# A change to a kernel

A Trainium2 kernel in raw Bass. Each change is traced through the code before it is run; then its result is given, and at the end why.

## The inputs

The reference program's inputs, by name, type and shape:

~~~text
x: float32 [16, 256, 512]
ctx_2048: float32 [16, 256, 512]
L0_attn_Wq: float32 [512, 512]
L0_attn_bq: float32 [512]
L0_attn_Wk: float32 [512, 512]
L0_attn_bk: float32 [512]
L0_attn_Wv: float32 [512, 512]
L0_attn_bv: float32 [512]
L0_attn_Wo: float32 [512, 512]
L0_attn_bo: float32 [512]
L0_attn_slopes: float32 [16]
L0_xattn_ssm_kernel: float32 [32, 512]
L0_xattn_D: float32 [32]
L0_ffn_router_gate: float32 [8, 512]
L0_ffn_expert_gate_up: float32 [8, 512, 512]
L0_ffn_expert_down: float32 [8, 256, 512]
~~~

## The kernel

This version passes the check below. Parts that the changes do not touch are left out, as marked.

~~~python
from contextlib import ExitStack
import concourse.bass as bass
from concourse import mybir
F32 = mybir.dt.float32
F32R = mybir.dt.float32r
BF16 = mybir.dt.bfloat16
I32 = mybir.dt.int32
U32 = mybir.dt.uint32
ALU = mybir.AluOpType
ACT = mybir.ActivationFunctionType
AX_X = mybir.AxisListType.X
P = 128
# ... lines 13 to 17 left out
def wait_apart(engine, semaphore, value, passed):
    engine.wait_ge(semaphore, value)
    engine.sem_inc(passed, 1)
def reciprocal_sqrt(pool, out, variance, var_eps, scratch, step, count, done, passed):
    pool.tensor_scalar(var_eps, variance, EPS, None, ALU.add).then_inc(step, 1)
    wait_apart(pool, step, count + 1, passed)
    pool.tensor_scalar(out.bitcast(I32), var_eps.bitcast(I32), -0.5, RSQRT_MAGIC, ALU.mult, ALU.add).then_inc(step, 1)
    n = 2
    for i in range(NEWTON_STEPS):
        wait_apart(pool, step, count + n, passed)
        pool.tensor_tensor(scratch, var_eps, out, ALU.mult).then_inc(step, 1)
        wait_apart(pool, step, count + (n + 1), passed)
        pool.tensor_tensor(scratch, scratch, out, ALU.mult).then_inc(step, 1)
        wait_apart(pool, step, count + (n + 2), passed)
        pool.tensor_scalar(scratch, scratch, -0.5, 1.5, ALU.mult, ALU.add).then_inc(step, 1)
        wait_apart(pool, step, count + (n + 3), passed)
        last = pool.tensor_tensor(out, out, scratch, ALU.mult)
        n += 4
        if i < NEWTON_STEPS - 1:
            last.then_inc(step, 1)
    last.then_inc(done, 1)
def build_decoder(nc, x, ctx_t, wq_t, bq, wk_t, bk, wv_t, bv, wo_t, bo, slopes,
                  ssm_kernel, ssm_d, router_t, gate_up, down, out):
    B, T, E = x.shape
    H = slopes.shape[0]
    DH = E // H
    TT = T // P
    EC = E // P
    NT = B * TT
    HPC = P // DH
    Q_SCALE = DH ** -0.5
    SH = ssm_kernel.shape[0]
    SD = T // SH
    NE = router_t.shape[1]
    FI = down.shape[1]
    assert TT == 2 and EC == 4 and HPC == 4 and H == 16 and SD == 8 and B % 2 == 0
    x_tiles = x.rearrange("b (t p) e -> p (b t) e", p=P)
    out_tiles = out.rearrange("b (t p) e -> p (b t) e", p=P)
    with ExitStack() as whole:
        def sem(name):
            return whole.enter_context(nc.semaphore(name))
        def sbuf(name, shape, dt=F32, scope=whole):
            return scope.enter_context(nc.sbuf_tensor(name, shape, dt))
        def psum(name, shape, scope):
            return scope.enter_context(nc.psum_tensor(name, shape, F32))
        passed = sem("passed")
        ident = sbuf("ident", [P, P])
        all_stats = sbuf("all_stats", [P, NT, 6])
        all_moments = sbuf("all_moments", [P, NT, 2])
        all_rstd = sbuf("all_rstd", [P, NT])
        var_eps = sbuf("var_eps", [P, NT])
# ... lines 69 to 76 stand in the diff
            x_res = sbuf("x_res", [P, NT, E], scope=later)
            ctx_g = sbuf("ctx_g", [P, EC, GB * T], scope=later)
        x1_load = [sem(f"x1_load{g}") for g in range(2)]
        ctx_load = sem("ctx_load")
        x1_rstd = sem("x1_rstd")
        ctx_view = ctx_t.rearrange("(m p) n -> p m n", p=P)
        x1_rows = nc.dram_tensor("x1_rows", [B * T, E], F32)
        x1_tiles = x1_rows.rearrange("(n p) e -> p n e", p=P)
        kernel_pad = nc.dram_tensor("kernel_pad", [SH, P + E], F32)
        N_TOK = B * T
        TOP = 2
        N_TILES = TOP * N_TOK // P + NE
        TOKEN, BACK, SCORE, PAIR_ROW = 0, 1, 2, 4
        NO_ROW = 1.0e6
        TABLE_ROWS = NE * N_TOK + NE * P
        row_table = nc.dram_tensor("row_table", [TABLE_ROWS, PAIR_ROW], F32)
        xn_rows = nc.dram_tensor("xn_rows", [N_TOK, E], F32)
        with ExitStack() as scope:
            def sb(name, shape, dt=F32):
                return sbuf(name, shape, dt, scope)
            WEIGHT_BUFS = 2
            wq, wk, wv = [[sb(f"{name}_{part}", [P, EC, E], F32R) for part in ("hi", "lo")]
                          for name in ("wq", "wk", "wv")]
            xn_t = [sb(f"xn_t_{part}", [P, EC, T], F32R) for part in ("hi", "lo")]
            w_in = [sb(f"w_in{i}", [P, 2, E]) for i in range(WEIGHT_BUFS)]
            q_hi, q_lo, k_hi, k_lo = [sb(name, [P, EC, T], F32R) for name in ("q_hi", "q_lo", "k_hi", "k_lo")]
            x_in = [sb(f"x_in{i}", [P, TT, E]) for i in range(2)]
            xn = sb("xn", [P, TT, E])
            free_rows = sb("free_rows", [P, TABLE_ROWS // P, PAIR_ROW])
            x1_stats_of = sb("x1_stats_of", [P, TT, 6])
            x1_moments_of = sb("x1_moments_of", [P, TT, 2])
            stats = sb("stats", [P, TT, 6])
            moments = sb("moments", [P, TT, 2])
            rstd = sb("rstd", [P, TT])
            x_mid = [sb(f"x_mid{i}", [P, TT, E]) for i in range(2)]
            wo = [sb(f"wo_{part}", [P, EC, E], F32R) for part in ("hi", "lo")]
            bq_col = sb("bq_col", [P, EC])
            bk_col = sb("bk_col", [P, EC])
            bv_row = sb("bv_row", [P, E])
            bo_row = sb("bo_row", [P, E])
            slope_row = sb("slope_row", [P, H])
            slope_scaled = sb("slope_scaled", [P, H])
            dist_i = sb("dist_i", [P, T + P], I32)
            dist = sb("dist", [P, T + P])
            dist_neg = sb("dist_neg", [P, T + P])
            alibi = [sb(f"alibi{i}", [P, T + P]) for i in range(2)]
# ... lines 123 to 253 left out
            def _(pool):
                pool.memset(ident[:], 0.0).then_inc(consts, 1)
                pool.wait_ge(consts, 1)
                pool.affine_select(out=ident[:], in_=ident[:], compare_op=ALU.not_equal, fill=1.0, base=0,
# ... lines 258 to 307 left out
            def _(pe):
                def x_transposes(k, par, bank_read, read):
                    b = batch(k, par)
                    pe.wait_ge(xn_ready, b * TT + TT)
                    for half in range(2):
                        if bank_read is not None:
                            pe.wait_ge(bank_read, read + half)
                        for c in range(2):
                            for tt in range(TT):
                                e = 2 * half + c
                                last = pe.transpose(ps_proj[:, half, c * T + tt * P:c * T + tt * P + P],
                                                    xn[:, tt, e * P:e * P + P], ident[:])
# ... lines 320 to 348 left out
                def o_transposes(k, par, v_read):
                    pe.wait_ge(o_kept, batch(k, par) * TT + TT)
                    for half in range(2):
                        if v_read is not None:
                            pe.wait_ge(v_kept, v_read + half)
                        for c in range(2):
                            for tt in range(TT):
                                e = 2 * half + c
                                last = pe.transpose(ps_proj[:, half, c * T + tt * P:c * T + tt * P + P],
                                                    o_norm[:, tt, e * P:e * P + P], ident[:])
# ... lines 359 to 376 left out
                def probs_transposes(k, par, h):
# ... lines 378 to 380 left out
                    for jt in range(TT):
                        for tt in range(TT):
                            last = pe.transpose(ps_probs_t[h % 2][:, jt, tt * P:tt * P + P],
                                                probs[h % 2][:, tt, jt * P:jt * P + P], ident[:])
# ... lines 385 to 446 left out
            def _(dve):
# ... lines 448 to 455 left out
                def normalise(k, par, tt):
                    dve.wait_ge(rstd_ready, batch(k, par) + 1)
                    dve.tensor_scalar(xn[:, tt, :], x_in[par][:, tt, :], moments[:, tt, 0:1], rstd[:, tt:tt + 1],
                                      ALU.subtract, ALU.mult).then_inc(xn_ready, 1)
                def keep_t_lo(k, par, to, kept):
                    for half in range(2):
                        dve.wait_ge(kept, batch(k, par) * 4 + (2 * half + 1))
                        dve.tensor_tensor(to[1][:, 2 * half:2 * half + 2, :],
                                          ps_proj[:, half, :].rearrange("p (c t) -> p c t", t=T),
                                          to[0][:, 2 * half:2 * half + 2, :], ALU.subtract).then_inc(kept, 1)
                def keep_q_lo(k, par, half):
                    n = batch(k, par) * (2 * EC) + half * 4
                    for c in range(2):
                        f = 2 * half + c
                        dve.wait_ge(q_kept, n + (2 + c))
                        dve.scalar_tensor_tensor(q_lo[:, f, :], ps_proj[:, half, c * T:c * T + T], bq_col[:, f:f + 1],
                                                 q_hi[:, f, :], ALU.add, ALU.subtract).then_inc(q_kept, 1)
                def keep_k_lo(k, par, half):
                    n = batch(k, par) * (2 * EC) + half * 4
                    for c in range(2):
                        f = 2 * half + c
                        dve.wait_ge(k_kept, n + (2 + c))
                        dve.scalar_tensor_tensor(k_lo[:, f, :], ps_proj[:, half, c * T:c * T + T], bk_col[:, f:f + 1],
                                                 k_hi[:, f, :], ALU.add, ALU.subtract).then_inc(k_kept, 1)
# ... lines 480 to 573 left out
                def split_lo(n):
                    w, half = halves[n]
                    dve.wait_ge(w_hi_ready, n + 1)
                    dve.tensor_tensor(w[1][:, 2 * half:2 * half + 2, :], w_in[n % WEIGHT_BUFS][:],
                                      w[0][:, 2 * half:2 * half + 2, :], ALU.subtract).then_inc(w_ready, 1)
# ... lines 579 to 619 left out
            def _(act):
                def keep_t_hi(k, par, to, done, kept):
                    for half in range(2):
# ... lines 623 to 625 left out
                        act.activation(to[0][:, 2 * half:2 * half + 2, :], ps_proj[:, half, :], ACT.Copy)\
# ... lines 627 to 659 left out
                def keep_probs_t(k, par, h):
# ... lines 661 to 664 left out
                    act.activation(probs_t[h % 2][:], ps_probs_t[h % 2][:], ACT.Copy).then_inc(probs_t_kept[h % 2], 1)
# ... lines 666 to 692 left out
                def split_hi(n):
                    w, half = halves[n]
                    act.wait_ge(w_load[n % WEIGHT_BUFS], n // WEIGHT_BUFS * 16 + 16)
                    act.activation(w[0][:, 2 * half:2 * half + 2, :], w_in[n % WEIGHT_BUFS][:], ACT.Copy)\
# ... lines 697 to 717 left out
        TAP_BUFS = 4
# ... lines 719 to 724 left out
        with ExitStack() as scope:
            def sb(name, shape, dt=F32):
                return sbuf(name, shape, dt, scope)
# ... lines 728 to 752 left out
            Y_START, PRODS_START, XT_START, X2_START = TAP_BUFS, 2, 2, 8
# ... lines 754 to 762 left out
            def _(sp):
                for g in range(2):
# ... lines 765 to 767 left out
                    with sp.Fori(0, SH // TAP_BUFS) as k:
                        for r in range(TAP_BUFS):
                            sp.wait_ge(y_ready, k * TAP_BUFS + (g * SH + r + 1 - TAP_BUFS + Y_START))
# ... lines 771 to 773 left out
            def _(pool):
                def form_pairs(g, k, par):
                    pool.wait_ge(y_ready, k * 2 + (g * SH + par + 1 - 2 + Y_START))
# ... lines 777 to 802 left out
            def _(pe):
                pe.sem_inc(y_ready, Y_START)
                pe.sem_inc(c_xt_done, XT_DONE_START)
                def x_transposes(g, k, par):
# ... lines 807 to 809 left out
                    for c in range(EC):
                        for tt in range(TT):
                            last = pe.transpose(ps_y[par][:, c, tt * P:tt * P + P], xn_g[par][:, tt, c * P:c * P + P],
                                                ident[:])
# ... lines 814 to 826 left out
                for g in range(2):
# ... lines 828 to 837 left out
                    for t in range(GT):
                        bank = ps_y[t % 8 // EC][:, t % EC, :]
                        pe.wait_ge(x2_ready, g * GT + t + 1 - 8 + X2_START)
                        for c in range(EC):
                            last = pe.transpose(bank[:, c * P:c * P + P], q_g[:, c, t * P:t * P + P], ident[:])
                        last.then_inc(zt_done, 1)
            @block.scalar
            def _(act):
                act.sem_inc(c_xt_kept, XT_START)
                for g in range(2):
                    with act.Fori(0, GB // 2) as k:
                        for par in range(2):
# ... lines 850 to 853 left out
                            act.activation(q_g[:, :, ds(k * (2 * T) + par * T, T)], ps_y[par][:, :, 0:T], ACT.Copy)\
# ... lines 855 to 858 left out
            def _(dve):
                dve.sem_inc(prods_ready, PRODS_START)
                dve.sem_inc(x2_ready, X2_START)
                dve.sem_inc(z_ready, Z_START)
                def row(tile, t):
                    return tile[:, ds(t, 1), :].rearrange("p o e -> p (o e)")
                def normalise(g, k, par):
                    n = k * 2 + (par + g * GB)
                    dve.wait_ge(c_xt_done, n + (1 - 2 + XT_DONE_START))
                    for tt in range(TT):
                        t = n * TT + tt
                        dve.tensor_scalar(xn_g[par][:, tt, :], row(x_res, t), all_moments[:, ds(t, 1), 0], all_rstd[:, ds(t, 1)],
                                          ALU.subtract, ALU.mult).then_inc(c_xn, 1)
                def multiply(g, k, par):
                    h, own = k * 2 + (par + g * SH), k * 2 + par
                    dve.wait_ge(y_ready, h + (1 + Y_START))
# ... lines 875 to 926 left out
        BUFS = 4
        AHEAD = 3
        FC = FI // P
        ROUTE_OPS = 24
        assert NE == 8 and N_TILES % RING == 0 and N_BATCHES % 2 == 0 and ROUNDS >= 2 and RING == 2 * BUFS
        with ExitStack() as scope:
            def sb(name, shape, dt=F32):
                return sbuf(name, shape, dt, scope)
            w_gu_lo = sb("w_gu_lo", [P, NE, EC, 2 * FI], F32R)
# ... lines 936 to 940 left out
            def sb_in(part, name, shape, dt=F32):
                return sbuf(name, shape, dt, part)
            with ExitStack() as routing:
                xn_c = [sb_in(routing, f"xn_c{i}", [P, E]) for i in range(2 * BATCH)]
                w_half = [sb_in(routing, f"w_half{i}", [P, 2, 2 * FI]) for i in range(2)]
# ... lines 946 to 978 left out
                tile_start = sb_in(routing, "tile_start", [P, N_TILES])
            with ExitStack() as tiling:
                pair_row = [sb_in(tiling, f"pair_row{i}", [P, PAIR_ROW]) for i in range(RING)]
                take = [sb_in(tiling, f"take{i}", [P, 1], U32) for i in range(RING)]
                back = [sb_in(tiling, f"back{i}", [P, 1], U32) for i in range(RING)]
                srow = [sb_in(tiling, f"srow{i}", [P, E]) for i in range(BUFS)]
                st = [[sb_in(tiling, f"st_{part}{i}", [P, EC, P], F32R) for part in ("hi", "lo")] for i in range(2)]
                silu_g = [sb_in(tiling, f"silu_g{i}", [P, FI]) for i in range(2)]
                hidden = [sb_in(tiling, f"hidden{i}", [P, FI]) for i in range(2)]
                hidden_t = [sb_in(tiling, f"hidden_t{i}", [P, FC, P]) for i in range(2)]
                y_row = [sb_in(tiling, f"y_row{i}", [P, E]) for i in range(BUFS)]
            ps_x = psum("ps_x", [P, 2, E], scope)
            ps_gu = psum("ps_gu", [P, 2, 2 * FI], scope)
            ps_ht = psum("ps_ht", [P, E], scope)
            ps_down = psum("ps_down", [P, 2, E], scope)
            ps_count = psum("ps_count", [P, E], scope)
            ps_logit = [ps_gu[:, i, :] for i in range(2)]
            ps_rank = ps_ht
            router_load = sem("router_load")
            w_load = sem("w_load")
            w_half_load = [sem(f"w_half_load{i}") for i in range(2)]
            w_gu_hi_ready = sem("w_gu_hi_ready")
            w_gu_ready = [sem(f"w_gu_ready{i}") for i in range(2)]
            m_consts = sem("m_consts")
            m_rstd_step = sem("m_rstd_step")
            m_rstd = sem("m_rstd")
            m_stats = sem("m_stats")
            m_moments = sem("m_moments")
            n_ready = sem("n_ready")
            n_stored = [sem(f"n_stored{i}") for i in range(2 * BATCH)]
            nt_done = sem("nt_done")
            nt_kept = sem("nt_kept")
            logits_done = sem("logits_done")
            logits_read = sem("logits_read")
            const_step = sem("const_step")
            route = sem("route")
            gap_ready = sem("gap_ready")
            ratio_ready = sem("ratio_ready")
            chosen_ready = sem("chosen_ready")
            ranked = sem("ranked")
            pair_rows_ready = sem("pair_rows_ready")
            pairs_scattered = [sem(f"pairs_scattered{i}") for i in range(2)]
            summed = sem("summed")
            counted = sem("counted")
            list_step = sem("list_step")
            tiles_known = sem("tiles_known")
            pair_load = [sem(f"pair_load{i}") for i in range(RING)]
# ... lines 1026 to 1032 stand in the diff
            ht_done = sem("ht_done")
            ht_kept = sem("ht_kept")
            down_done = sem("down_done")
# ... lines 1036 to 1042 stand in the diff
            assert NT == NE * BATCH and 2 * FI == E
            def row(tile, t):
                return tile[:, ds(t, 1), :].rearrange("p o e -> p (o e)")
            def first_round(k):
                return isinstance(k, int) and k == 0
            def rounds(eng, n, per_round, emit):
                for k in (0, None, n - 1):
                    if k is None and n == 2:
                        pass
                    elif k is None:
                        with eng.Fori(1, n - 1) as k:
                            for r in range(per_round):
                                emit(k, r, False)
                    else:
                        for r in range(per_round):
                            emit(k, r, k == n - 1)
            def route_steps(eng, emit):
                rounds(eng, ROUNDS, 2, lambda k, par, last: emit(k, par, last and par == 1))
            def batch_after(k, par):
                return (k, 1) if par == 0 else (k + 1, 0)
            def batch_before(k, par):
                return (k, 0) if par == 1 else (k - 1, 1)
            def batch_no(k, par):
                return k * 2 + par
            def tile_steps(eng, emit):
                rounds(eng, N_TILES // RING, RING, emit)
            def at(kk, r, ahead=0):
                return (kk + 1, r + ahead - RING) if r + ahead >= RING else (kk, r + ahead)
            def exists(last, r, ahead):
                return not (last and r + ahead >= RING)
            def tile_no(kk, r):
                return kk * RING + r
            def split_lo(eng, half, e):
                lo, hi = [w[:, ds(e, 1), 2 * half:2 * half + 2, :].rearrange("p o c f -> p (o c) f")
                          for w in (w_gu_lo, w_gu_hi)]
                eng.tensor_tensor(lo, w_half[half][:], hi, ALU.subtract).then_inc(w_gu_ready[half], 1)
            def turn(kk, r):
                return kk * (RING // BUFS) + r // BUFS
            block = scope.enter_context(nc.Block())
            @block.sync
            def _(sp):
                sp.dma_start(w_router[:], router_t.rearrange("(c p) n -> p c n", p=P)).then_inc(router_load, 16)
                for e in range(NE):
                    sp.wait_ge(n_ready, e * (NT // NE) + 1)
                    if e:
                        sp.wait_ge(x2_stored, e * 16)
                    tiles = slice(e * (NT // X2_STORES), (e + 1) * (NT // X2_STORES))
                    sp.dma_start(out_tiles[:, tiles, :], x_res[:, tiles, :]).then_inc(x2_stored, 16)
                    sp.dma_start(w_down[:, e, :, :], down[e].rearrange("(c p) n -> p c n", p=P)).then_inc(w_load, 16)
# ... lines 1092 to 1101 left out
                def load_pairs(kk, r, last):
                    n = tile_no(kk, r)
                    if not first_round(kk):
                        wait_apart(sp, y_ready, n + 1 - RING + Y_START, passed)
# ... lines 1106 to 1109 left out
                for i in range(BUFS):
                    sp.wait_ge(y_scattered[i], N_TILES // BUFS * 16)
            @block.gpsimd
            def _(pool):
# ... lines 1114 to 1140 left out
                def route_step(k, par, last):
                    if not (first_round(k) and par == 0):
# ... lines 1143 to 1149 left out
                def gather(kk, r):
                    n = tile_no(kk, r)
                    wait_apart(pool, take_ready, n + 1, passed)
                    if not (first_round(kk) and r < BUFS):
                        wait_apart(pool, st_done, n + 1 - BUFS, passed)
                    pool.indirect_dma_start(
                        out=srow[r % BUFS][:], out_offset=None, in_=xn_rows[:, :],
                        in_offset=bass.IndirectOffsetOnAxis(ap=take[r][:, 0:1], axis=0), bounds_check=N_TOK - 1,
                        oob_is_err=False).then_inc(row_load[r % BUFS], 16)
                def tile_step(kk, r, last):
                    if exists(last, r, AHEAD):
                        gather(*at(kk, r, AHEAD))
                    wait_apart(pool, y_ready, tile_no(kk, r) + 1 + Y_START, passed)
                    if not (first_round(kk) and r == 0):
                        wait_apart(pool, y_scattered[(r - 1) % BUFS], turn(kk, r - 1) * 16 + 16, passed)
                    pool.indirect_dma_start(
                        out=out_rows, out_offset=bass.IndirectOffsetOnAxis(ap=back[r][:, 0:1], axis=0),
                        in_=y_row[r % BUFS][:], in_offset=None, bounds_check=N_TOK - 1,
                        oob_is_err=False, compute_op=ALU.add).then_inc(y_scattered[r % BUFS], 16)
# ... lines 1169 to 1174 left out
            @block.tensor
            def _(pe):
                pe.sem_inc(down_done, DOWN_START)
                def n_transposes(k, par, i):
                    t = batch_no(k, par) * BATCH + i
                    pe.wait_ge(n_ready, t + 1)
                    pe.wait_ge(nt_kept, t + 1 - 2 + NT_START)
                    for c in range(EC):
                        last = pe.transpose(ps_x[:, i % 2, c * P:c * P + P], xn_c[par * BATCH + i][:, c * P:c * P + P],
                                            ident[:])
                    last.then_inc(nt_done, 1)
                def logits(k, par, i):
                    t = batch_no(k, par) * BATCH + i
                    pe.wait_ge(nt_kept, t + 1 + NT_START)
                    if i == 0 and not first_round(k):
                        pe.wait_ge(logits_read, batch_no(k, par) - 1)
                    for c in range(EC):
                        last = pe.matmul(ps_logit[par][:, i * NE:i * NE + NE], xt_c[i % 2][:, c, :], w_router[:, c, :],
                                         start=(c == 0), stop=(c == EC - 1))
                    if i == BATCH - 1:
                        last.then_inc(logits_done, 1)
                def rank(k, par):
                    pe.wait_ge(chosen_ready, batch_no(k, par) + 1)
                    cols = BATCH * NE
                    pe.matmul(ps_rank[:, 0:cols], before_b[:], chosen_b[:, :, :], start=True, stop=False)
                    for d in range(1, BATCH):
                        pe.matmul(ps_rank[:, d * NE:cols], ones_b[:], chosen_b[:, 0:BATCH - d, :], start=False, stop=False)
                    pe.matmul(ps_rank[:, 0:cols], ones_b[:], lane_sum_b[:].unsqueeze(1).to_broadcast([P, BATCH, NE]),
                              start=False, stop=True).then_inc(ranked, 1)
                def route_step(k, par, last):
                    for i in range(BATCH):
                        if i + 1 < BATCH:
                            n_transposes(k, par, i + 1)
                        elif not last:
                            n_transposes(*batch_after(k, par), 0)
                        logits(k, par, i)
                        if i == 1 and not (first_round(k) and par == 0):
                            rank(*batch_before(k, par))
                    if last:
                        rank(k, par)
                pe.wait_ge(router_load, 16)
                pe.wait_ge(m_consts, 14)
                n_transposes(0, 0, 0)
                route_steps(pe, route_step)
                pe.wait_ge(summed, N_BATCHES)
                pe.matmul(ps_count[:, 0:NE], ones_b[:], lane_sum_b[:], start=True, stop=True).then_inc(counted, 1)
# ... lines 1221 to 1235 stand in the diff
                            last = pe.matmul(ps_gu[:, r % 2, :], st[r % 2][x_part][:, c, :],
                                             w_gu[w_part][:, ds(e, 1), c, :].rearrange("p o f -> p (o f)"),
                                             start=(c == 0 and w_part == x_part == 0), stop=(c == EC - 1 and x_part == 1))
                    last.then_inc(gu_done, 1)
                def h_transposes(kk, r):
                    n = tile_no(kk, r)
                    pe.wait_ge(hidden_ready, n + 1 + HIDDEN_START)
                    pe.wait_ge(ht_kept, n + KEPT_START)
                    for c in range(FC):
                        last = pe.transpose(ps_ht[:, c * P:c * P + P], hidden[r % 2][:, c * P:c * P + P], ident[:])
                    last.then_inc(ht_done, 1)
                def down_rows(kk, r, e):
                    n = tile_no(kk, r)
                    pe.wait_ge(ht_kept, n + 1 + KEPT_START)
                    pe.wait_ge(y_ready, n + 1 - 2 + Y_START)
                    for c in range(FC):
                        last = pe.matmul(ps_down[:, r % 2, :], hidden_t[r % 2][:, c, :],
                                         w_down[:, ds(e, 1), c, :].rearrange("p o f -> p (o f)"),
                                         start=(c == 0), stop=(c == FC - 1))
                    last.then_inc(down_done, 1)
                def tile_step(kk, r, last):
                    e = expert(kk, r)
                    if exists(last, r, 1):
                        e_next = expert(*at(kk, r, 1))
                    if exists(last, r, 2):
                        s_transposes(*at(kk, r, 2))
                    h_transposes(kk, r)
                    if exists(last, r, 1):
                        gate_and_up(*at(kk, r, 1), e_next)
                    down_rows(kk, r, e)
                pe.wait_ge(w_load, 16 * NE)
                for half in range(2):
                    pe.wait_ge(w_gu_ready[half], NE)
                pe.wait_ge(tiles_known, 1)
                s_transposes(0, 0)
                s_transposes(0, 1)
                gate_and_up(0, 0, expert(0, 0))
                tile_steps(pe, tile_step)
            @block.scalar
# ... lines 1275 to 1281 stand in the diff
                        act.wait_ge(w_half_load[half], e * 16 + 16)
                        act.activation(w_gu_hi[:, ds(e, 1), 2 * half:2 * half + 2, :].rearrange("p o c f -> p (o c) f"),
                                       w_half[half][:], ACT.Copy).then_inc(w_gu_hi_ready, 1)
                def score_ratio(k, par):
                    act.wait_ge(gap_ready, batch_no(k, par) + 1)
                    act.activation(ratio[par][:], ratio[par][:], ACT.Exp).then_inc(ratio_ready, 1)
                def route_step(k, par, last):
                    for i in range(BATCH):
                        t = batch_no(k, par) * BATCH + i
                        buf = par * BATCH + i
                        act.wait_ge(n_ready, t + 1)
                        if not first_round(k):
                            act.wait_ge(n_stored[buf], k * 16)
                        act.dma_start(xn_view[:, ds(t, 1), :], xn_c[buf][:].unsqueeze(1)).then_inc(n_stored[buf], 16)
                        act.wait_ge(nt_done, t + 1)
                        act.activation(xt_c[i % 2][:], ps_x[:, i % 2, :], ACT.Copy).then_inc(nt_kept, 1)
                        if i == 1 and not (first_round(k) and par == 0):
                            score_ratio(*batch_before(k, par))
                    if not first_round(k):
                        split_hi(batch_no(k - 1, par))
                    if last:
                        score_ratio(k, par)
                        split_hi(NE - 2)
                        split_hi(NE - 1)
# ... lines 1306 to 1312 stand in the diff
                    act.wait_ge(hidden_ready, n + 1 - 2 + HIDDEN_START)
                    act.activation(silu_g[r % 2][:], ps_gu[:, r % 2, 0:FI], ACT.Silu).then_inc(silu_ready, 1)
                def weigh(kk, r):
                    n = tile_no(kk, r)
                    act.wait_ge(down_done, n + 1 + DOWN_START)
                    if not (first_round(kk) and r < BUFS):
                        act.wait_ge(y_scattered[r % BUFS], turn(kk, r) * 16)
                    act.activation(y_row[r % BUFS][:], ps_down[:, r % 2, :], ACT.Copy,
                                   scale=pair_row[r][:, SCORE:SCORE + 1]).then_inc(y_ready, 1)
                def tile_step(kk, r, last):
                    if exists(last, r, 2):
                        keep_st(*at(kk, r, 2))
                    if exists(last, r, 1):
                        silu_of(*at(kk, r, 1))
                    weigh(kk, r)
                keep_st(0, 0)
                keep_st(0, 1)
                silu_of(0, 0)
                tile_steps(act, tile_step)
            @block.vector
# ... lines 1333 to 1338 stand in the diff
                        buf = par * BATCH + i
                        if not first_round(k):
                            dve.wait_ge(nt_done, t + 1 - 2 * BATCH)
                            dve.wait_ge(n_stored[buf], k * 16)
                        dve.tensor_scalar(xn_c[buf][:], row(x_res, t), all_moments[:, ds(t, 1), 0], all_rstd[:, ds(t, 1)],
                                          ALU.subtract, ALU.mult).then_inc(n_ready, 1)
                def route_batch(k, par):
                    b = batch_no(k, par)
                    steps = [0]
                    def chain(instruction):
                        steps[0] += 1
                        instruction.then_inc(route, 1)
                        wait_apart(dve, route, b * ROUTE_OPS + steps[0], passed)
                    def by_token(tile):
                        return tile[:].unsqueeze(2).to_broadcast([P, BATCH, NE])
                    logit = ps_logit[par][:, 0:BATCH * NE].rearrange("p (t n) -> p t n", n=NE)
                    numbers = backward[:].unsqueeze(1).to_broadcast([P, BATCH, NE])
                    wait_apart(dve, logits_done, b + 1, passed)
                    for s, values in enumerate((logit, rest[:])):
                        chain(dve.tensor_reduce(best[s][:], values, AX_X, ALU.max))
                        chain(dve.tensor_tensor(is_best[:], values, by_token(best[s]), ALU.is_equal))
                        chain(dve.tensor_tensor(is_best[:], is_best[:], numbers, ALU.mult))
                        chain(dve.tensor_reduce(which[:], is_best[:], AX_X, ALU.max))
                        chain(dve.tensor_tensor(one_hot[:, :, s, :], numbers, by_token(which), ALU.is_equal))
                        if s == 0:
                            chain(dve.scalar_tensor_tensor(rest[:], one_hot[:, :, 0, :], -3.0e38, logit, ALU.mult, ALU.add))
                            dve.sem_inc(logits_read, 1)
                    dve.tensor_tensor(chosen_b[:], one_hot[:, :, 0, :], one_hot[:, :, 1, :], ALU.add).then_inc(chosen_ready, 1)
                    dve.tensor_tensor(ratio[par][:], best[1][:], best[0][:], ALU.subtract).then_inc(gap_ready, 1)
                    if not first_round(k):
                        wait_apart(dve, pairs_scattered[par], k * (BATCH * TOP * 16), passed)
                    def run(instruction):
                        steps[0] += 1
                        instruction.then_inc(route, 1)
                        return steps[0]
                    def need(operation):
                        wait_apart(dve, route, b * ROUTE_OPS + operation, passed)
                    run(dve.tensor_copy(pair_rows[par][:, :, :, 0:2], pair[:, ds(b * BATCH, BATCH), :, :]))
                    wait_apart(dve, ratio_ready, b + 1, passed)
                    added = run(dve.tensor_scalar(ratio_sum[:], ratio[par][:], 1.0, None, ALU.add))
                    wait_apart(dve, ranked, b + 1, passed)
                    placed = run(dve.tensor_tensor(place[:], ps_rank[:, 0:BATCH * NE].rearrange("p (t n) -> p t n", n=NE),
                                                   first_row[:].unsqueeze(1).to_broadcast([P, BATCH, NE]), ALU.add))
                    need(added)
                    first_score = run(dve.reciprocal(pair_rows[par][:, :, 0, SCORE], ratio_sum[:]))
                    need(placed)
                    for s in range(TOP):
# ... lines 1386 to 1397 left out
                    dve.sem_inc(pair_rows_ready, 1)
                    need(in_all)
                    need(run(dve.tensor_copy(lane_sum_b[:], lane_sum[:])))
                    dve.sem_inc(summed, 1)
                    assert steps[0] <= ROUTE_OPS
                    dve.sem_inc(route, ROUTE_OPS - steps[0])
                def route_step(k, par, last):
# ... lines 1405 to 1407 left out
                    if not (first_round(k) and par == 0):
# ... lines 1409 to 1418 left out
                        dve.bn_aggr(all_moments[:, t - 1, :], all_stats[:, t - 1, :]).then_inc(m_moments, 1)
                dve.wait_ge(m_consts, 14)
                for n, (to, of) in enumerate(((backward, backward_i), (first_row, first_row_i), (pair, pair_i),
                                              (tile_iota, tile_iota_i))):
                    dve.tensor_copy(to[:], of[:]).then_inc(const_step, 1)
                dve.wait_ge(const_step, 4)
                dve.wait_ge(m_rstd, 1)
                rounds(dve, ROUNDS, 2, route_step)
                step = [0]
                def chain(instruction):
                    step[0] += 1
                    instruction.then_inc(list_step, 1)
                    dve.wait_ge(list_step, step[0])
                dve.wait_ge(counted, 1)
                chain(dve.tensor_scalar(tiles_i[:], ps_count[:, 0:NE], float(P - 1), None, ALU.add))
                chain(dve.tensor_scalar(tiles_i[:], tiles_i[:], 7, None, ALU.arith_shift_right))
                chain(dve.tensor_copy(tiles_f[:], tiles_i[:]))
                chain(dve.tensor_tensor_scan(tile_end[:], ones_f[:], tiles_f[:], 0.0, ALU.mult, ALU.add))
                chain(dve.tensor_tensor(tile_past[:], tile_iota[:].unsqueeze(2).to_broadcast([P, N_TILES, NE]),
                                        tile_end[:].unsqueeze(1).to_broadcast([P, N_TILES, NE]), ALU.is_ge))
                chain(dve.tensor_reduce(tile_expert[:], tile_past[:], AX_X, ALU.add))
                chain(dve.tensor_tensor(tile_past[:], tile_past[:], tiles_f[:].unsqueeze(1).to_broadcast([P, N_TILES, NE]),
                                        ALU.mult))
                chain(dve.tensor_reduce(tile_start[:], tile_past[:], AX_X, ALU.add))
                chain(dve.tensor_tensor(tile_iota[:], tile_iota[:], tile_start[:], ALU.subtract))
                chain(dve.tensor_scalar(tile_iota[:], tile_iota[:], float(P), None, ALU.mult))
                chain(dve.scalar_tensor_tensor(tile_start[:], tile_expert[:], float(N_TOK), tile_iota[:], ALU.mult, ALU.add))
                chain(dve.tensor_copy(tile_row_i[:], tile_start[:]))
                chain(dve.tensor_scalar(tile_expert[:], tile_expert[:], float(NE - 1), None, ALU.min))
                dve.tensor_copy(tile_expert_i[:], tile_expert[:]).then_inc(tiles_known, 1)
                dve.wait_ge(w_gu_hi_ready, 2 * NE - 1)
                split_lo(dve, 0, NE - 1)
                def read_pairs(kk, r):
                    n = tile_no(kk, r)
                    dve.wait_ge(pair_load[r], kk * 16 + 16)
                    if not first_round(kk):
                        dve.wait_ge(y_scattered[r % BUFS], turn(kk, r) * 16 - 16)
                    dve.tensor_copy(take[r][:], pair_row[r][:, TOKEN:TOKEN + 1])
                    dve.tensor_copy(back[r][:], pair_row[r][:, BACK:BACK + 1]).then_inc(take_ready, 1)
                def keep_ht(kk, r):
                    n = tile_no(kk, r)
                    dve.wait_ge(ht_done, n + 1)
                    dve.wait_ge(down_done, n + 1 - 2 + DOWN_START)
                    dve.tensor_copy(hidden_t[r % 2][:].rearrange("p c t -> p (c t)"), ps_ht[:, 0:FI]).then_inc(ht_kept, 1)
                def gated(kk, r):
                    dve.wait_ge(silu_ready, tile_no(kk, r) + 1)
# ... lines 1465 to 1473 stand in the diff
                    keep_ht(kk, r)
                    if exists(last, r, AHEAD + 1):
                        read_pairs(*at(kk, r, AHEAD + 1))
                    if exists(last, r, 1):
                        gated(*at(kk, r, 1))
                for r in range(AHEAD + 1):
                    read_pairs(0, r)
                keep_st_lo(0, 0)
                keep_st_lo(0, 1)
                gated(0, 0)
                tile_steps(dve, tile_step)
def kernel(x, ctx_2048, L0_attn_Wq, L0_attn_bq, L0_attn_Wk, L0_attn_bk, L0_attn_Wv, L0_attn_bv,
           L0_attn_Wo, L0_attn_bo, L0_attn_slopes, L0_xattn_ssm_kernel, L0_xattn_D,
           L0_ffn_router_gate, L0_ffn_expert_gate_up, L0_ffn_expert_down):
    import numpy as np
    import concourse.bacc as bacc
    from concourse.bass_utils import run_bass_kernel_spmd
    B, T, E = x.shape
    n_experts, _, two_f = L0_ffn_expert_gate_up.shape
    laid_out = {
        "x": x,
        "ctx_t": np.transpose(ctx_2048, (2, 0, 1)).reshape(E // P, P, B * T)[:, ::-1].reshape(E, B * T),
        "wq_t": np.transpose(L0_attn_Wq), "bq": np.transpose(np.reshape(L0_attn_bq, (E // P, P))),
        "wk_t": np.transpose(L0_attn_Wk), "bk": np.transpose(np.reshape(L0_attn_bk, (E // P, P))),
        "wv_t": np.transpose(L0_attn_Wv), "bv": L0_attn_bv,
        "wo_t": np.transpose(L0_attn_Wo), "bo": L0_attn_bo,
        "slopes": L0_attn_slopes,
        "ssm_kernel": L0_xattn_ssm_kernel, "ssm_d": L0_xattn_D,
        "router_t": np.transpose(L0_ffn_router_gate),
        "gate_up": np.transpose(np.reshape(L0_ffn_expert_gate_up, (n_experts, E, two_f // 2, 2)), (0, 1, 3, 2)),
        "down": L0_ffn_expert_down,
    }
    nc = bacc.Bacc("TRN2", target_bir_lowering=False, num_devices=1)
    arrays, args = {}, []
    for name, a in laid_out.items():
        a = np.ascontiguousarray(a)
        arrays[f"in_{name}"] = a
        args.append(nc.dram_tensor(f"in_{name}", a.shape, mybir.dt.from_np(a.dtype), kind="ExternalInput").ap())
    args.append(nc.dram_tensor("out", (B, T, E), F32, kind="ExternalOutput").ap())
    build_decoder(nc, *args)
    r = run_bass_kernel_spmd(nc, [arrays], core_ids=[0])
    return r.results[0]["out"]
~~~

## The check

Each version is built for the chip and then run in the instruction-level simulator with its race detector on. The run must end, and the outputs must be finite and agree with the reference within bounds. A version can fail by a data race, a semaphore race, a deadlock, NaN or inf, wrong values, a read of memory that it has not written, or a refusal by the build. The simulator fills memory that was never written with NaN and refuses most reads of bytes that still belong to an earlier tile. The race detector takes semaphore waits and drains, with what follows from them, as order. Queue order serves between TensorE's matmuls and transposes, except in the row-tile case below; on another engine it does not order a compute instruction's write after an earlier compute instruction's read, whatever the distance. It also counts as data races, when nothing orders them, two engines on one PSUM bank and 32-partition quadrant, reads included; two matmuls from different row tiles of one tiling mode into one bank and quadrant; and two Pool instructions in which different Q7 cores both read or both write the same 16 partitions, the cores being counted from each operand's start partition. A wait on an engine's compute instruction covers its earlier compute instructions. Most reads of SBUF or PSUM bytes last written under another tensor's name are refused, padding included.

## Change 1, to the kernel above

~~~diff
--- before.py
+++ after.py
@@ -69,8 +69,6 @@
         newton = sbuf("newton", [P, NT])
         GB = B // 2
         GT = GB * TT
-        NE = router_t.shape[1]
-        FI = down.shape[1]
         with ExitStack() as last_of_all:
             w_gu_hi = sbuf("w_gu_hi", [P, NE, EC, 2 * FI], F32R, scope=last_of_all)
         with ExitStack() as later:
@@ -1026,7 +1024,8 @@
             take_ready = sem("take_ready")
             row_load = [sem(f"row_load{i}") for i in range(BUFS)]
             st_done = sem("st_done")
-            st_kept = sem("st_kept")
+            st_hi_kept = sem("st_hi_kept")
+            st_lo_kept = sem("st_lo_kept")
             gu_done = sem("gu_done")
             silu_ready = sem("silu_ready")
             hidden_ready = sem("hidden_ready")
@@ -1036,7 +1035,7 @@
             y_ready = sem("y_row_ready")
             y_scattered = [sem(f"y_scattered{i}") for i in range(BUFS)]
             x2_stored = sem("x2_stored")
-            NT_START, HIDDEN_START, DOWN_START, Y_START, KEPT_START = 2, 2, 2, 2, 1
+            NT_START, ST_LO_START, HIDDEN_START, DOWN_START, Y_START, KEPT_START = 2, 2, 2, 2, 2, 1
             xn_view = xn_rows.rearrange("(t p) e -> p t e", p=P)
             out_rows = out.rearrange("b t e -> (b t) e")
             X2_STORES = NE
@@ -1221,15 +1220,15 @@
                 def s_transposes(kk, r):
                     n = tile_no(kk, r)
                     pe.wait_ge(row_load[r % BUFS], turn(kk, r) * 16 + 16)
-                    pe.wait_ge(st_kept, n * 2 + KEPT_START)
+                    pe.wait_ge(st_lo_kept, n + 1 - 2 + ST_LO_START)
                     for c in range(EC):
-                        last = pe.transpose(ps_x[:, 0, c * P:c * P + P], srow[r % BUFS][:, c * P:c * P + P], ident[:])
+                        last = pe.transpose(ps_x[:, r % 2, c * P:c * P + P], srow[r % BUFS][:, c * P:c * P + P], ident[:])
                     last.then_inc(st_done, 1)
                 def expert(kk, r):
                     return pe.value_load(tile_expert_i[0:1, ds(tile_no(kk, r), 1)], min_val=0, max_val=NE - 1)
                 def gate_and_up(kk, r, e):
                     n = tile_no(kk, r)
-                    pe.wait_ge(st_kept, n * 2 + 2 + KEPT_START)
+                    pe.wait_ge(st_lo_kept, n + 1 + ST_LO_START)
                     pe.wait_ge(hidden_ready, n + 1 - 2 + HIDDEN_START)
                     for c in range(EC):
                         for x_part, w_part in ((0, 0), (0, 1), (1, 0)):
@@ -1275,7 +1274,6 @@
             def _(act):
                 act.sem_inc(nt_kept, NT_START)
                 act.sem_inc(y_ready, Y_START)
-                act.sem_inc(st_kept, KEPT_START)
                 def split_hi(e):
                     act.wait_ge(x2_stored, e * 16 + 16)
                     for half in range(2):
@@ -1306,7 +1304,7 @@
                 route_steps(act, route_step)
                 def keep_st(kk, r):
                     act.wait_ge(st_done, tile_no(kk, r) + 1)
-                    act.activation(st[r % 2][0][:], ps_x[:, 0, :], ACT.Copy).then_inc(st_kept, 1)
+                    act.activation(st[r % 2][0][:], ps_x[:, r % 2, :], ACT.Copy).then_inc(st_hi_kept, 1)
                 def silu_of(kk, r):
                     n = tile_no(kk, r)
                     act.wait_ge(gu_done, n + 1)
@@ -1333,6 +1331,7 @@
             def _(dve):
                 dve.sem_inc(hidden_ready, HIDDEN_START)
                 dve.sem_inc(ht_kept, KEPT_START)
+                dve.sem_inc(st_lo_kept, ST_LO_START)
                 def n_rows(k, par):
                     for i in range(BATCH):
                         t = batch_no(k, par) * BATCH + i
@@ -1465,9 +1464,9 @@
                     dve.tensor_tensor(hidden[r % 2][:], ps_gu[:, r % 2, FI:2 * FI], silu_g[r % 2][:], ALU.mult)\
                        .then_inc(hidden_ready, 1)
                 def keep_st_lo(kk, r):
-                    dve.wait_ge(st_kept, tile_no(kk, r) * 2 + 1 + KEPT_START)
-                    dve.tensor_tensor(st[r % 2][1][:].rearrange("p c t -> p (c t)"), ps_x[:, 0, :],
-                                      st[r % 2][0][:].rearrange("p c t -> p (c t)"), ALU.subtract).then_inc(st_kept, 1)
+                    dve.wait_ge(st_hi_kept, tile_no(kk, r) + 1)
+                    dve.tensor_tensor(st[r % 2][1][:].rearrange("p c t -> p (c t)"), ps_x[:, r % 2, :],
+                                      st[r % 2][0][:].rearrange("p c t -> p (c t)"), ALU.subtract).then_inc(st_lo_kept, 1)
                 def tile_step(kk, r, last):
                     if exists(last, r, 2):
                         keep_st_lo(*at(kk, r, 2))
~~~

### Trace

1. The hunks, in order.
 - Removes a second `NE = router_t.shape[1]` and `FI = down.shape[1]`.
 - Replaces semaphore `st_kept` by `st_hi_kept` and `st_lo_kept`.
 - Adds `ST_LO_START` = 2 to the constants tuple.
 - `s_transposes`: new wait on `st_lo_kept`; output moves from `ps_x[:, 0, ...]` to `ps_x[:, r % 2, ...]`. `gate_and_up`: wait moves to `st_lo_kept`.
 - ACT: drops `act.sem_inc(st_kept, KEPT_START)`.
 - `keep_st`: reads `ps_x[:, r % 2, :]`, increments `st_hi_kept`.
 - DVE: adds `dve.sem_inc(st_lo_kept, ST_LO_START)`.
 - `keep_st_lo`: waits `st_hi_kept`, reads `ps_x[:, r % 2, :]`, increments `st_lo_kept`.

2. Names. Does `w_gu_hi = sbuf("w_gu_hi", [P, NE, EC, 2 * FI], ...)` still find `NE` and `FI`? Both are assigned at the top of `build_decoder`, right after `SD = T // SH`, from the same expressions. The deleted lines were duplicates. The tuple has six names and the values 2, 2, 2, 2, 2, 1, so `KEPT_START` stays 1, as `ht_kept` needs. Every printed use of `st_kept` is replaced; the left-out parts cannot be searched.

3. Semaphore count. One is added net. The Trainium skill gives 256 per NeuronCore; the total cannot be formed because declarations are left out. The printed last phase has about 50, so nothing points to the limit.

4. PSUM geometry. `ps_x` is `[P, 2, E]` with E = 512 (EC = 4, P = 128), so each half is 512 × 4 = 2048 bytes. The last-phase PSUM tensors take 2 + 2 + 1 + 2 + 1 = 8 banks of 2 KiB, all whole banks. Index `r % 2` therefore picks one whole bank, and a transpose writes columns `c*128..c*128+127` for c = 0..3 inside it. Since RING == 2 * BUFS = 8, n = kk*8 + r has the parity of r, and `at()` keeps that parity when it wraps (r = 6, ahead 2 gives kk + 1, r = 0). The producer and both consumers of a tile use the same parity.

5. Write after read on a `ps_x` bank. `s_transposes` waits `st_lo_kept >= n + 1 - 2 + 2` = n + 1. With start 2, that asks for n - 1 finished lo parts, tiles 0..n-2.
 - n = 0: needs 1, value 2, passes.
 - n = 1: needs 2, passes; it writes bank 1, not bank 0.
 - n = 2: needs 3, so lo(0) is done; bank 0 was last read by hi(0) and lo(0).
 - n = 11: needs 12, so lo(0)..lo(9); bank 1 was last used by tile 9.
 - Last tile n = N_TILES - 1: lo(N_TILES - 3) is done, the last user of that bank.
 Does this also cover ACT's read? lo(n-2) waits `st_hi_kept >= (n-2) + 1`, with no start value and one increment per hi, so hi(n-2) has completed. The PE write follows both reads.

6. Could two engines now be in one bank at once? ACT's hi(n) waits `st_done >= n + 1`, so it follows the transposes of tile n. DVE's lo(n) waits hi(n), so the two readers are serial. The new overlap is PE writing n + 1 while ACT or DVE reads n, or ACT reading n + 1 while DVE reads n: these are different banks, and the PSUM rule asks for separation by bank and quadrant only. No conflict.

7. Entry into bank 1 from routing. `n_transposes` used `ps_x[:, i % 2, ...]`, and ACT copied it out under `nt_kept`. Is ACT's last copy finished before `s_transposes(0, 1)` writes bank 1? On the last batch PE runs `logits(k, par, i)` for every i, ending with `pe.wait_ge(nt_kept, t + 1 + NT_START)` at t = NT - 1. That requires all NT copies, and these waits precede the tile phase on PE. Closed for both banks.

8. Data readiness for `gate_and_up`. The wait `st_lo_kept >= n + 1 + 2` asks for n + 1 lo parts, 0..n. For n = 0: value 3, after lo(0). For n = 5: 8 = 2 + 6, after lo(5). lo(n) follows hi(n) through `st_hi_kept`, so both `st[r % 2][0]` and `st[r % 2][1]` are written. The bound does not fall short by one.

9. Write after read on `st`. hi(n+2) overwrites `st[n % 2][0]`, read by gate_and_up(n) and lo(n). PE issues s(0), s(1), gate(0), then per step n: s(n+2), h(n), gate(n+1), down(n). gate(n) lies in step n - 1 (gate(0) in the prologue), before s(n+2). hi(n+2) waits `st_done >= n + 3`, the increment of s(n+2)'s last transpose. TensorE matmuls complete in program order according to the Trainium skill, and that wait covers the earlier gate(n). lo(n) was required by s(n+2) itself: `st_lo_kept >= n + 3`. lo(n+2) inherits all this through hi(n+2). For n = 0, s(2) follows gate(0) and needs value 3. Closed.

10. Does the loosened wait lose order elsewhere? Formerly s(n) needed lo(n-1). `srow` is guarded by `row_load` and by gather's `st_done` wait, both unchanged. `hidden`, `silu_g`, `ps_gu`, `ps_ht` and `ps_down` have their own unchanged `hidden_ready`, `silu_ready`, `ht_kept`, `y_ready` and `down_done` waits. For example gated(n) waits silu(n), hence gate(n), which PE issues after h(n-1) and so after h(n-2), the reader of that `hidden` buffer.

11. `st` may reuse routing memory. hi(1) can now precede lo(0). Could it overwrite routing data still read? Before s(0), PE waits `w_gu_ready[half]` at NE for both halves, `tiles_known`, and `row_load[0]`. DVE's last printed routing read, `split_lo(dve, 0, NE - 1)`, is covered by `w_gu_ready[0]`. What DVE does between there and lo(0) is `read_pairs`, touching only `pair_row`, `take` and `back`. Dropping lo(0) before s(1) exposes no printed reader.

12. Semaphore races. `st_hi_kept` is raised only by ACT's `keep_st`, and `st_lo_kept` only by DVE: the starting 2 and then one per lo. The starting increment comes before the DVE routing work; lo(0) is reached only after s(0), whose wait needs that starting value. So no lo increment can stand in for the start. Each wait corresponds to a definite count from one engine. Unlike `st_kept`, no two engines share a count.

13. Deadlock. Prologue: s(0) and s(1) pass on the start of 2; hi(0), lo(0), gate(0), silu(0), gated(0) follow in order. Step n: s(n+2) needs lo(n), in DVE step n - 2 or the prologue. hi(n+2) and lo(n+2) then run. h(n) needs gated(n), from DVE step n - 1, and its `ht_kept` condition needs keep_ht(n-1). keep_ht(n) follows h(n). gate(n+1) needs lo(n+1), from DVE step n - 1. down(n) needs keep_ht(n), weigh(n) needs down(n). No edge points to a later step. Tail: `exists(last, r, 2)` suppresses s, hi and lo alike, so counts stop together at N_TILES.

14. Operands. `keep_st_lo` still has one PSUM input, one SBUF input and an SBUF output of 512 columns; `keep_st` stays ACT from PSUM. Shapes and dtypes are unchanged, and the TensorE output remains one bank.

15. Weighing: no fault is found. The riskiest access is the transpose of tile n into `ps_x[:, r % 2, ...]` while tile n - 1 is still being read. `pe.wait_ge(st_lo_kept, n + 1 - 2 + ST_LO_START)` orders it after both reads of tile n - 2, and tile n - 1 has the other bank. The remaining doubt is in left-out lines. The forecast is a pass.

Verdict before the run: it passes the check (chance of passing: 93 in 100).

### Result

The version passed the check.

## Why change 1 passed

A near version failed with a semaphore race:

~~~text
SemaphoreRace: PE (I-7577) waits for semaphore $228 st_kept >= 3, which can be met by Activation (I-10119) (incremented it to 2), DVE (I-11288) (incremented it to 3) and also by Activation (I-10119) (incremented it to 2), Activation (I-10121) (incremented it to 4): on hardware the wait may pass after either.
~~~

From that version to this one (the hunks that bear on the fault; 2 others are left out):

~~~diff
--- before.py
+++ after.py
@@ -1025,5 +1025,6 @@
             row_load = [sem(f"row_load{i}") for i in range(BUFS)]
             st_done = sem("st_done")
-            st_kept = sem("st_kept")
+            st_hi_kept = sem("st_hi_kept")
+            st_lo_kept = sem("st_lo_kept")
             gu_done = sem("gu_done")
             silu_ready = sem("silu_ready")
@@ -1220,6 +1221,5 @@
                     n = tile_no(kk, r)
                     pe.wait_ge(row_load[r % BUFS], turn(kk, r) * 16 + 16)
-                    if not (first_round(kk) and r == 0):
-                        pe.wait_ge(st_kept, n * 2 - 2 + KEPT_START)
+                    pe.wait_ge(st_lo_kept, n + 1 - 2 + ST_LO_START)
                     for c in range(EC):
                         last = pe.transpose(ps_x[:, r % 2, c * P:c * P + P], srow[r % BUFS][:, c * P:c * P + P], ident[:])
@@ -1229,5 +1229,5 @@
                 def gate_and_up(kk, r, e):
                     n = tile_no(kk, r)
-                    pe.wait_ge(st_kept, n * 2 + 2 + KEPT_START)
+                    pe.wait_ge(st_lo_kept, n + 1 + ST_LO_START)
                     pe.wait_ge(hidden_ready, n + 1 - 2 + HIDDEN_START)
                     for c in range(EC):
@@ -1275,5 +1275,4 @@
                 act.sem_inc(nt_kept, NT_START)
                 act.sem_inc(y_ready, Y_START)
-                act.sem_inc(st_kept, KEPT_START)
                 def split_hi(e):
                     act.wait_ge(x2_stored, e * 16 + 16)
@@ -1306,5 +1305,5 @@
                 def keep_st(kk, r):
                     act.wait_ge(st_done, tile_no(kk, r) + 1)
-                    act.activation(st[r % 2][0][:], ps_x[:, r % 2, :], ACT.Copy).then_inc(st_kept, 1)
+                    act.activation(st[r % 2][0][:], ps_x[:, r % 2, :], ACT.Copy).then_inc(st_hi_kept, 1)
                 def silu_of(kk, r):
                     n = tile_no(kk, r)
@@ -1465,7 +1465,7 @@
                        .then_inc(hidden_ready, 1)
                 def keep_st_lo(kk, r):
-                    dve.wait_ge(st_kept, tile_no(kk, r) * 2 + 1 + KEPT_START)
+                    dve.wait_ge(st_hi_kept, tile_no(kk, r) + 1)
                     dve.tensor_tensor(st[r % 2][1][:].rearrange("p c t -> p (c t)"), ps_x[:, r % 2, :],
-                                      st[r % 2][0][:].rearrange("p c t -> p (c t)"), ALU.subtract).then_inc(st_kept, 1)
+                                      st[r % 2][0][:].rearrange("p c t -> p (c t)"), ALU.subtract).then_inc(st_lo_kept, 1)
                 def tile_step(kk, r, last):
                     if exists(last, r, 2):
~~~

The change lets ACT copy tile n + 1 out of one `ps_x` bank while DVE still subtracts tile n in the other, so ACT's and DVE's completions are no longer strictly alternating. The place where that could most easily break is the count that PE waits on.

In the near version both engines raised `st_kept`. Its PE wait `pe.wait_ge(st_kept, n * 2 + 2 + KEPT_START)` is 3 at n = 0 and is meant to follow the first lo part. The message shows two ways to 3: Activation to 2 then DVE to 3, or Activation to 2 and Activation again to 4. In the second, PE may read `st[0][1]` before DVE has written it.

Here `st_hi_kept` is raised only by `keep_st`, and `st_lo_kept` only by DVE, start included. `pe.wait_ge(st_lo_kept, n + 1 + ST_LO_START)` asks for 3 at n = 0, which only lo(0) can give. Bank reuse is kept by `pe.wait_ge(st_lo_kept, n + 1 - 2 + ST_LO_START)`: tile 2 needs 3, hence lo(0), which itself followed hi(0).

The deciding rule, that a wait must not be satisfiable by an increment that it did not count and that is ordered neither after the wait nor after the increments it counted, is the one the message applies. The kernel before the change shared `st_kept` safely because `pe.wait_ge(st_kept, n * 2 + KEPT_START)` held each tile's transposes until the previous lo part.

On a chip. No chip run of this version is shown, and a pass in the simulator leaves that open.

The trace in hindsight. Step 12 decided it: each count has one raising engine, "no two engines share a count"; steps 5 and 8 give the right values, 3 for tile 2's bank reuse and 3 for gate_and_up(0). Step 3's "about 50" is low: the printed last phase holds 58 semaphores after the change, not counting the `n_stored` ones; its conclusion is not affected. Steps 2 and 3 left doubts over unprinted uses of `st_kept` and the semaphore total; the pass settles both. Step 11 rested partly on left-out routing lines; the pass shows no race there in the simulator.

To carry over. When double-buffering lets two engines that share one counting semaphore run out of strict alternation, check for each wait whether another mix of increments can reach its value, through an increment ordered neither after the wait nor after the increments it counts; a semaphore per engine closes it.
